# GNN edge kernel: one-hot tiles redistributed between ScalarE and VectorE, and the next pair's edge and target matmuls issued before the last look-up chunk

A Trainium2 kernel in raw Bass, reviewed for correctness before it was run.

## The reference

~~~python
import numpy as np
import jax
import jax.numpy as jnp
def _softmax(x, axis=-1):
    return jax.nn.softmax(x, axis=axis)
def _gelu(x):
    return jax.nn.gelu(x, approximate=True)
def _silu(x):
    return jax.nn.silu(x)
def _sigmoid(x):
    return jax.nn.sigmoid(x)
def _layernorm(x, axis=-1, eps=1e-05):
    m = jnp.mean(x, axis=axis, keepdims=True)
    v = jnp.var(x, axis=axis, keepdims=True)
    return (x - m) / jnp.sqrt(v + eps)
def _scatter_add(tgt, idx, src, axis=0):
    return tgt.at[idx].add(src)
def _segment_sum(src, seg, n):
    return jax.ops.segment_sum(src, seg, n)
kernel_name = 'mk_gnn_preln_d1_gnn_r8_3a1a56'
def setup_inputs(seed: int=0):
    np.random.seed(seed)
    _w = jnp.asarray
    def _rec_inputs():
        import jax
        import jax.numpy as jnp
        _gk = jax.random.key(seed)
        x = -0.0009044 + 1 * jax.random.normal(jax.random.fold_in(_gk, 1), (12500, 32), jnp.float32)
        src = jax.random.randint(jax.random.fold_in(_gk, 2), (400000,), 0, 12500, jnp.int32)
        dst = jax.random.randint(jax.random.fold_in(_gk, 3), (400000,), 0, 12500, jnp.int32)
        _o = jnp.argsort(dst, stable=True)
        src = src[_o]
        dst = dst[_o]
        edge_attr_32 = 0.000196303 + 1.00016 * jax.random.normal(jax.random.fold_in(_gk, 11), (400000, 32), jnp.float32)
        return (x, src, dst, edge_attr_32)
    x, src, dst, edge_attr_32 = _rec_inputs()
    def _L0_gnn_setup():
        import jax, jax.numpy as jnp
        import numpy as np
        N_NODES = 6250
        N_EDGES = 100000
        X_DIM = 32
        E_DIM = 32
        HID = 64
        OUT = 32
        key = jax.random.key(seed)
        ks = jax.random.split(key, 6)
        x = jax.random.normal(ks[0], (N_NODES, X_DIM), dtype=jnp.float32)
        edge_index = jax.random.randint(ks[1], (2, N_EDGES), 0, N_NODES, dtype=jnp.int64)
        edge_attr = jax.random.normal(ks[2], (N_EDGES, E_DIM), dtype=jnp.float32)
        in_dim = 2 * X_DIM + E_DIM
        W1 = jax.random.normal(ks[3], (in_dim, HID), dtype=jnp.float32) * (1.0 / np.sqrt(in_dim))
        b1 = jnp.zeros((HID,), dtype=jnp.float32)
        W2 = jax.random.normal(ks[4], (HID, OUT), dtype=jnp.float32) * (1.0 / np.sqrt(HID))
        b2 = jnp.zeros((OUT,), dtype=jnp.float32)
        return {'x': x, 'edge_index': edge_index, 'edge_attr': edge_attr, 'W1': W1, 'b1': b1, 'W2': W2, 'b2': b2}
    _L0_gnn_all = _L0_gnn_setup()
    _L0_gnn_in = {k: v for k, v in _L0_gnn_all.items() if k in ('W1', 'b1', 'W2', 'b2')}
    del _L0_gnn_all
    return {'x': x, 'src': src, 'dst': dst, 'edge_attr_32': edge_attr_32, 'L0_gnn_W1': _L0_gnn_in['W1'], 'L0_gnn_b1': _L0_gnn_in['b1'], 'L0_gnn_W2': _L0_gnn_in['W2'], 'L0_gnn_b2': _L0_gnn_in['b2']}
def reference(x, src, dst, edge_attr_32, L0_gnn_W1, L0_gnn_b1, L0_gnn_W2, L0_gnn_b2):
    import jax
    import jax.numpy as jnp
    def _L0_gnn_ref(x, edge_index, edge_attr, W1, b1, W2, b2):
        import jax, jax.numpy as jnp
        import numpy as np
        N_NODES = 6250
        N_EDGES = 100000
        X_DIM = 32
        E_DIM = 32
        HID = 64
        OUT = 32
        num_nodes = x.shape[0]
        rol, col = (edge_index[0], edge_index[1])
        e_feat = jnp.concatenate([x[rol], x[col], edge_attr], axis=-1)
        h = jax.nn.relu(e_feat @ W1 + b1)
        v = h @ W2 + b2
        x_cand = jax.ops.segment_max(v, col, num_segments=num_nodes)
        return jnp.maximum(x_cand, x[:, -v.shape[-1]:])
    edge_index = jnp.stack([src, dst])
    h = jnp.maximum(_layernorm(x, axis=-1), 0.0)
    x = x + _L0_gnn_ref(h, edge_index, edge_attr_32, L0_gnn_W1, L0_gnn_b1, L0_gnn_W2, L0_gnn_b2)
    return x
_drawn_inputs = setup_inputs
def setup_inputs(seed=0):
    import zlib
    import numpy as np
    out = dict(_drawn_inputs(seed))
    spreads = {'L0_gnn_b1': (0.0, 0.1), 'L0_gnn_b2': (0.0, 0.1)}
    factors = {}
    for name, (base, spread) in spreads.items():
        noise = np.random.default_rng([zlib.crc32(name.encode()), seed]).standard_normal(out[name].shape)
        drawn = base * np.exp(spread * noise) if base else spread * noise
        out[name] = jnp.asarray(drawn.astype(out[name].dtype))
    for name, factor in factors.items():
        out[name] = (out[name] * factor).astype(out[name].dtype)
    return out
~~~

## The kernel before

This version passed the check below.

Parts that the change does not touch are left out, as marked.

~~~python
from contextlib import ExitStack
import concourse.bass as bass
from concourse import mybir
F32, F32R, BF16 = mybir.dt.float32, mybir.dt.float32r, mybir.dt.bfloat16
I16, I32, U32 = mybir.dt.int16, mybir.dt.int32, mybir.dt.uint32
ALU = mybir.AluOpType
ACT = mybir.ActivationFunctionType
AX_X = mybir.AxisListType.X
N, E, F, HID = 12500, 400000, 32, 64
EPS = 1e-5
P = 128
D = 16
BIG = 1.5e38
A = 4
LANES = P // A
R = 16
BLK = LANES * R
AHEAD = 7
EARLY = 6
IX_AT = 4
LANE = E // A
STARTS = [a * LANE for a in range(A)]
PICKS = 4
GATHERS = R - PICKS
GATHERED = GATHERS * LANES
PICKED = PICKS * LANES
MINIS = 4
MINI = 2 * PICKED
SHORT_GATHERED = LANES
SHORT = BLK + SHORT_GATHERED + PICKED
SHORT_AT = (LANE - MINIS * MINI - SHORT) // (2 * BLK)
PAIRS = SHORT_AT + 1 + MINIS
assert LANES == F == 32 and E == A * LANE and SHORT_AT * 2 * BLK + SHORT + MINIS * MINI == LANE and SHORT_AT % 2 == 0
TURNS = -(-(SHORT_AT + 1) // AHEAD)
DOUBLE_TURNS = TURNS // 2
RING_PAIRS = TURNS * AHEAD
# ... lines 37 to 48 left out
WIDE = A * PICKED
PARTS = 2
BURST = 2
SLACK = 6
BURSTS = 2 * GATHERS // BURST
assert GATHERS % BURST == 0
assert BURSTS * BURST == 2 * GATHERS
FOLD = 4
SIDES = 2
FOLD_BITS, SIDE_BITS = FOLD.bit_length() - 1, SIDES.bit_length() - 1
WIDE_TILES = N // (SIDES * FOLD * P)
IN_WIDE = WIDE_TILES * SIDES * FOLD * P
LEFT = N - IN_WIDE
FOLD_TILES = -(-LEFT // (FOLD * P))
TILES = WIDE_TILES + FOLD_TILES
UNITS = WIDE_TILES * SIDES + FOLD_TILES
assert FOLD_TILES == 1 and LEFT % FOLD == 0 and FOLD == 1 << FOLD_BITS and SIDES == 1 << SIDE_BITS and FOLD * F == P and WIDE <= 512
CHUNK = [4, 3, 3, 3]
BY_DVE = [2, 0, 1, 1]
BY_ACT = [n - d for n, d in zip(CHUNK, BY_DVE)]
CHUNKS = len(CHUNK)
CHUNK_AT = [sum(CHUNK[:c]) for c in range(CHUNKS)]
ACT_AT = [sum(BY_ACT[:c]) for c in range(CHUNKS)]
ACT_ALL = sum(BY_ACT)
DVE_AT = [sum(d > 0 for d in BY_DVE[:c]) for c in range(CHUNKS)]
DVE_ALL = sum(d > 0 for d in BY_DVE)
RING = 2
RING_AT = [0, CHUNK[0], 0, CHUNK[0]]
RING_TILES = CHUNK[0] + CHUNK[1]
MASKS = 2
assert BURSTS < TILES and sum(CHUNK) == TILES and CHUNKS % RING == 0 and CHUNK[2] <= CHUNK[0] and CHUNK[3] <= CHUNK[1] and min(BY_ACT) > 0
NJ = -(-N // P)
NP = P * NJ
HB = 7
NHB = NJ // HB
QUAD = LANES * NJ
GROUP = LANES * HB
LAST_GROUP = N - (A - 1) * QUAD - (NHB - 1) * GROUP
FULL_Q, PART_K = LAST_GROUP // HB, LAST_GROUP % HB
FILL = GROUP - LAST_GROUP
assert HB * NHB == NJ and NHB % 2 == 0 and 0 < LAST_GROUP < GROUP and PART_K > 0
LEVELS = [(0, NHB - 3), (NHB - 3, NHB - 2), (NHB - 2, NHB - 1)]
SLOT_GROUPS = 2 * GATHERS // HB
PIECE = 112
SEARCH = 640
HALF = SEARCH // 2
BP, BT = 125, 5
BLOCKS = E // SEARCH
BE = BT * SEARCH
assert BP * BT == BLOCKS and BLOCKS * SEARCH == E
LOOK_UP = RING_TILES * 2 * WIDE + max(BY_ACT) * WIDE + 2 * GATHERED
GAP = NJ * F + 2 * UNITS * P + 2 * HALF - LOOK_UP
assert GAP > 0 and UNITS * PARTS * P >= (SEARCH + BE) * 3 // 2
RAW = 2 * GATHERS
RAW_PAIRS = 2
RAW_NORM = [3, 7]
CUT, CUT_BANKS = 512, 3
CUTS = -(-BE // CUT)
STAGED_FIRST = CUT_BANKS
TABLE_AT = [17, 18, 19, 22, 23, 24, 29]
CUT_UNITS = CUT // P
assert len(TABLE_AT) == CUTS == -(-UNITS // CUT_UNITS) and PARTS == 2
SQUARE_AT, STD_AT, WRITE_AT = 4, 6, 8
ZCOL = 1000
ZDMAS = E * F // (P * ZCOL)
CLEARS_IN_FLIGHT = 3
assert ZDMAS * P * ZCOL == E * F
LOW_TURNS = 5
LOW_ROWS = LOW_TURNS * P * ZCOL // F
# ... lines 118 to 120 left out
def cut_units(b):
    return slice(b * CUT_UNITS, min((b + 1) * CUT_UNITS, UNITS))
def wait(eng, sem, v):
    if not isinstance(v, int) or v > 0:
        eng.wait_ge(sem, v)
def build(nc, x, src, dst, edge_attr, W1, b1, W2, b2, out):
    ctx = ExitStack()
    with ctx:
        def sb(name, shape, dt=F32):
            return ctx.enter_context(nc.sbuf_tensor(name, shape, dt))
        def bank(name):
            return ctx.enter_context(nc.psum_tensor(name, [P, 512], F32))
        def sem(name):
            return ctx.enter_context(nc.semaphore(name))
        def dram(name, shape, dt=F32):
            return nc.dram_tensor(name, shape, dt, kind="Internal").ap()
# ... lines 137 to 142 left out
        with ExitStack() as set_up:
            x_sb = set_up.enter_context(nc.sbuf_tensor("x_sb", [P, NJ, F], F32))
            work = set_up.enter_context(nc.sbuf_tensor("work", [P, 2 * UNITS * P], F32))
            signs = set_up.enter_context(nc.sbuf_tensor("signs", [P, 2, 2, HALF], BF16))
            dst_i = set_up.enter_context(nc.sbuf_tensor("dst_i", [P, SEARCH + BE], I32))[0:BP]
            mask = set_up.enter_context(nc.sbuf_tensor("mask", [P, SEARCH + BE], BF16))[0:BP, 0:BE]
        with ExitStack() as look_ups:
            onehot = look_ups.enter_context(nc.sbuf_tensor("onehot", [P, RING_TILES, 2, WIDE], F32R))
            distance = look_ups.enter_context(nc.sbuf_tensor("distance", [P, max(BY_ACT), 2 * WIDE], BF16))
            src_t = look_ups.enter_context(nc.sbuf_tensor("src_t", [P, 2, GATHERED], F32))
            look_ups.enter_context(nc.sbuf_tensor("gap", [P, GAP], F32))
            table = look_ups.enter_context(nc.sbuf_tensor("table", [P, UNITS, PARTS, P], F32R))
        with ExitStack() as end:
            x_again = end.enter_context(nc.sbuf_tensor("x_again", [P, NJ, F], F32))
            out_sb = end.enter_context(nc.sbuf_tensor("out_sb", [P, NJ, F], F32))
        ctx.enter_context(nc.sbuf_tensor("kept", [P, LOOK_UP + GAP + UNITS * PARTS * P], F32))
# ... lines 159 to 173 left out
        B = A - 1
# ... lines 175 to 215 left out
        ps_layers = ctx.enter_context(nc.psum_tensor("ps_layers", [P, A, 512], F32))
# ... lines 217 to 222 left out
        FB = 2 * HB
# ... lines 224 to 293 left out
        X_LOADS = A + 4
        OUT_BATCHES = [slice(hb, hb + 2) for hb in range(0, NHB - 2, 2)] + [slice(hb, hb + 1) for hb in range(NHB - 2, NHB)]
        OUT_STORES = A * len(OUT_BATCHES) + 1
# ... lines 297 to 593 left out
        def _(act):
# ... lines 595 to 598 left out
            act.dma_start(bound_ix[:, :], bass.AP(dst.tensor, LANE - 1, [[LANE, B], [1, 1]]).bitcast(U32),
                          allow_slow_non_contiguous=True).then_inc(bounds_loaded, D)
            act.dma_start(bound_i[:, :], bass.AP(dst.tensor, LANE - 1, [[0, B], [LANE, B]]), allow_slow_non_contiguous=True).then_inc(bounds_loaded, D)
            def stage_edge(b):
                wait(act, mask_step, b - (CUT_BANKS - 1))
                at = cut(b)
                nc.scalar.copy(ps_cut[b % CUT_BANKS][0:BP, 0:at.stop - at.start],
                               dst_i[:, SEARCH - 1 + at.start:SEARCH - 1 + at.stop]).then_inc(edge_staged, 1)
            def stage_table(b):
                act.wait_ge(mask_step, CUTS)
                act.wait_ge(table_loaded, 2 * D)
                wait(act, table_cut, b - (CUT_BANKS - 1))
                at = cut_units(b)
                n = at.stop - at.start
# ... lines 613 to 615 left out
            for b in range(CUTS):
                wait(act, rise_cut, b - (CUT_BANKS - 1))
                at = cut(b)
                nc.scalar.copy(ps_cut[b % CUT_BANKS][0:BP, 0:at.stop - at.start], dst_i[:, at]).then_inc(before_staged, 1)
# ... lines 620 to 625 left out
            for j in range(NJ):
# ... lines 627 to 642 left out
                act.wait_ge(searched, j + 1)
                wait(act, counted, j * 2 - 2)
                nc.scalar.activation(signs[:, j % 2, :, :], found[:, :, 0:HALF], ACT.Sign, bias=below_node[:, j:j + 1], scale=-1.0,
                                     accum_out=above[:, j:j + 1]).then_inc(counted, 1)
# ... lines 647 to 651 left out
            act.wait_ge(weights_loaded, D * (3 * A + 5))
            def relu_pair(j, mini=False):
                wait(act, v_summed, j)
                rows, columns = (slice(0, HID), slice(0, MINI)) if mini else (slice(0, P), slice(0, BLK))
                for a in range(A):
                    act.wait_ge(hid_summed, j * A + (a + 1))
                    nc.scalar.activation(hid[rows, a, columns], ps_hid[a][rows, columns], ACT.Relu, bias=b1_col[rows, 0:1]).then_inc(hid_made, 1)
            def one_hot(j, slot, c):
                n = j * ACT_ALL + ACT_AT[c]
                before = BY_ACT[c - 1]
                for k in range(BY_ACT[c]):
                    i = CHUNK_AT[c] + BY_DVE[c] + k
                    wait(act, act_onehot_made, n + (min(k + 1, before) - before))
                    nc.scalar.activation(distance[:, k, :], picks[:, slot, 0, :, :].rearrange("p g w -> p (g w)"), ACT.Abs,
                                         bias=below_column[:, i:i + 1]).then_inc(distance_made, 1)
                wait(act, tiles_used, used_up_to(j, c - (RING - 1)))
                for k in range(BY_ACT[c]):
                    act.wait_ge(distance_made, n + (k + 1))
                    nc.scalar.activation(onehot[:, RING_AT[c] + BY_DVE[c] + k, :, :].rearrange("p g w -> p (g w)"),
                                         distance[:, k, :], ACT.Relu, bias=1.0, scale=-1.0).then_inc(act_onehot_made, 1)
            def pair(j, slot, turn, next_again=True, after_next=True, mini=False):
                relu_pair(j, mini)
                if next_again:
                    for c in range(2, CHUNKS):
                        one_hot(j + 2, slot, c)
                if after_next:
                    act.wait_ge(picks_loaded[1 - slot], turn * D + (2 + slot) * D)
                    one_hot(j + 3, 1 - slot, 0)
                    one_hot(j + 3, 1 - slot, 1)
            act.wait_ge(mask_written, 2 * D)
            act.wait_ge(table_step, 2 + SIDES * FOLD + PARTS)
            for j in range(2):
                act.wait_ge(picks_loaded[j], D)
                for c in range(CHUNKS):
                    one_hot(j, j, c)
            act.wait_ge(picks_loaded[0], 2 * D)
            one_hot(2, 0, 0)
            one_hot(2, 0, 1)
# ... lines 690 to 694 left out
            for j in range(SHORT_AT, PAIRS):
                pair(j, j % 2, j // 2, next_again=j + 2 < PAIRS, after_next=j + 3 < PAIRS, mini=j > SHORT_AT)
            act.wait_ge(onehot_made, PAIRS * DVE_ALL)
            act.wait_ge(side_found, PAIRS)
            act.wait_ge(dst_filled, 2 * PAIRS)
            for b, bank_ in enumerate(ps_floor):
                if b < A:
                    act.wait_ge(hid_made, A * PAIRS)
                if b == A:
                    act.wait_ge(max_scanned, 2 * PAIRS)
                nc.scalar.copy(bank_, h_sb[:, b * FB:(b + 1) * FB, :]).then_inc(floors_begun, 1)
            for groups in OUT_BATCHES:
# ... lines 707 to 712 left out
        def _(pe):
            for j in range(NJ):
                hb, k = j // HB, j % HB
                if k == 0 and hb:
                    pe.wait_ge(steps_made, (hb + 1) * BT)
                wait(pe, counted, j * 2 - 2)
                for t in range(BT):
                    if j == 0:
                        pe.wait_ge(rise_step, 2)
                        pe.wait_ge(steps_made, t + 1)
                        pe.wait_ge(hi_made, t + 1)
                    for half in range(2):
                        nc.tensor.matmul(ps_hid[j % 2 * 2 + half][:, 0:HALF + half], step[:, hb % 2, t, k * P:(k + 1) * P],
                                         rise_hi[:, t, half * HALF:(half + 1) * HALF + half], start=t == 0, stop=False)
                for t in range(BT):
                    if j == 0:
                        pe.wait_ge(lo_made, t + 1)
                    for half in range(2):
                        mm = nc.tensor.matmul(ps_hid[j % 2 * 2 + half][:, 0:HALF], step[:, hb % 2, t, k * P:(k + 1) * P],
                                              rise_lo[:, t, half * HALF:(half + 1) * HALF], start=False, stop=t == BT - 1)
                mm.then_inc(searched, 1)
            pe.wait_ge(weights_loaded, D * (3 * A + 5))
            pe.wait_ge(table_step, 2 + SIDES * FOLD + PARTS)
            def look_up(j, slot, c):
                if c == 0:
                    wait(pe, rows_masked, j * MASKS)
                if BY_DVE[c]:
                    pe.wait_ge(onehot_made, j * DVE_ALL + (DVE_AT[c] + 1))
                for t in range(CHUNK[c]):
                    if t == BY_DVE[c]:
                        pe.wait_ge(act_onehot_made, j * ACT_ALL + (ACT_AT[c] + BY_ACT[c]))
                    i = CHUNK_AT[c] + t
                    for side in range(SIDES if i < WIDE_TILES else 1):
                        last_tile = TILES - 1 if side == 0 else WIDE_TILES - 1
                        for part in range(PARTS):
                            for g in range(2):
                                mm = nc.tensor.matmul(ps_rows[g][side][:, 0:WIDE], table[:, i * SIDES + side, part, :],
                                                      onehot[:, RING_AT[c] + t, g, :],
                                                      start=(i + part == 0), stop=(i == last_tile and part == PARTS - 1))
                    mm.then_inc(tiles_used, 1)
            def layer_one(j, slot, ahead=True, short=False):
                wait(pe, max_scanned, j * 2)
                pe.wait_ge(onehot_made, j * DVE_ALL + (2 * DVE_ALL + 1 if ahead else (PAIRS - j) * DVE_ALL))
                pe.wait_ge(side_found, j + 2 if ahead else PAIRS)
                pe.wait_ge(dst_filled, j * 2 + 2 if ahead else PAIRS * 2)
                pe.wait_ge(ea_turned, j * 2 + 2)
                for g in range(2):
                    for a in range(A):
                        nc.tensor.matmul(ps_hid[a][g * HID:(g + 1) * HID, :], w_edge[chunk(a), :], ea_t[chunk(a), slot, g, :],
                                         start=True, stop=False)
                for g in range(2):
                    for a in range(A):
                        nc.tensor.matmul(ps_hid[a][g * HID:(g + 1) * HID, :], w_dst[chunk(a), :], dst_t[chunk(a), slot, g, :],
                                         start=False, stop=False)
                pe.wait_ge(src_turned, j * 2 + 2)
                gathered = [GATHERED, SHORT_GATHERED if short else GATHERED]
                for g in range(2):
                    for a in range(A):
                        nc.tensor.matmul(ps_hid[a][g * HID:(g + 1) * HID, 0:gathered[g]], w_src[chunk(a), :], src_t[chunk(a), g, 0:gathered[g]],
                                         start=False, stop=False)
                pe.wait_ge(rows_masked, j * MASKS + MASKS)
                for a in range(A):
                    for g in range(2):
                        mm = nc.tensor.matmul(ps_hid[a][g * HID:(g + 1) * HID, gathered[g]:gathered[g] + PICKED], w_src[:, :],
                                              picked_rows[:, slot, g, a * PICKED:(a + 1) * PICKED], start=False, stop=True)
                    mm.then_inc(hid_summed, 1)
            def layer_one_mini(j, slot, ahead, last=False):
                pe.wait_ge(max_scanned, j * 2 - 2 if last else j * 2)
                pe.wait_ge(onehot_made, j * DVE_ALL + (2 * DVE_ALL + 1) if ahead else PAIRS * DVE_ALL)
                pe.wait_ge(side_found, j + 2 if ahead else PAIRS)
                pe.wait_ge(dst_filled, j * 2 + 2 if ahead else PAIRS * 2)
                pe.wait_ge(ea_turned, j * 2 + 2)
                for a in range(A):
                    nc.tensor.matmul(ps_hid[a][0:HID, 0:MINI], w_edge[chunk(a), :], ea_t[chunk(a), slot, 0, 0:MINI], start=True, stop=False)
                for a in range(A):
                    nc.tensor.matmul(ps_hid[a][0:HID, 0:MINI], w_dst[chunk(a), :], dst_t[chunk(a), slot, 0, 0:MINI], start=False, stop=False)
                pe.wait_ge(rows_masked, j * MASKS + MASKS)
                for a in range(A):
                    for g in range(2):
                        mm = nc.tensor.matmul(ps_hid[a][0:HID, g * PICKED:(g + 1) * PICKED], w_src[:, :],
                                              picked_rows[:, slot, g, a * PICKED:(a + 1) * PICKED], start=False, stop=g == 1)
                    mm.then_inc(hid_summed, 1)
            def layer_two_mini(j, v, looked_up=False):
                if looked_up:
                    pe.wait_ge(rows_masked, PAIRS * MASKS)
                pe.wait_ge(hid_made, j * A + A)
                pe.sem_inc(layers_begun, 1)
                for a in range(A):
                    mm = nc.tensor.matmul(v[0][chunk(a), 0:MINI], w_out[0:HID, :], hid[0:HID, a, 0:MINI], start=True, stop=True)
                mm.then_inc(v_summed, 1)
            def layer_two(j, v=ps_v):
                pe.wait_ge(hid_made, j * A + A)
                pe.sem_inc(layers_begun, 1)
                for g in range(2):
                    for a in range(A):
                        mm = nc.tensor.matmul(v[g][chunk(a), :], w_out[g * HID:(g + 1) * HID, :], hid[g * HID:(g + 1) * HID, a, :],
                                              start=True, stop=True)
                mm.then_inc(v_summed, 1)
            def pair(j, slot, short=False, mini=False):
                if mini:
                    layer_one_mini(j, slot, True)
                else:
                    layer_one(j, slot, True, short)
                look_up(j + 2, slot, 0)
                if mini:
                    layer_two_mini(j, ps_v)
                else:
                    layer_two(j)
                for c in range(1, CHUNKS):
                    look_up(j + 2, slot, c)
            for j in range(2):
                for c in range(CHUNKS):
                    look_up(j, j, c)
            for j in range(2):
                pair(j, j)
            with pe.Fori(1, SHORT_AT // 2) as i:
                for slot in range(2):
                    pair(i * 2 + slot, slot)
            for j in range(SHORT_AT, PAIRS - 2):
                pair(j, j % 2, short=j == SHORT_AT, mini=j > SHORT_AT)
            for j in range(PAIRS - 2, PAIRS):
                layer_one_mini(j, j % 2, False, j == PAIRS - 1)
                layer_two_mini(j, ps_rows[j % 2], True)
        @block_.vector
        def _(dve):
            V = nc.vector
            V.memset(dst_i[0:1, 0:SEARCH], 0).then_inc(rise_step, 1)
            V.memset(rise_hi[:, :, SEARCH:SEARCH + 1], 1.0).then_inc(rise_step, 1)
            V.memset(wrapped[:, NHB - 1:NHB], float(E)).then_inc(packed_made, 1)
            V.memset(dst_t[:, 1, 1, BLK - 1:BLK], 0.0).then_inc(ends_set, 1)
            V.memset(max_t[:, 1, BLK - 1:BLK], -BIG).then_inc(ends_set, 1)
            V.memset(table_f[:, UNITS - 1, :], 0.0).then_inc(table_padded, 1)
            dve.wait_ge(numbers_made, 3)
            for a in range(A):
                V.tensor_scalar(node[chunk(a), :], node_i[chunk(a), :], float(a * (QUAD - GROUP)), None, ALU.add).then_inc(node_ready, 1)
            V.tensor_copy(column[:, :], column_i[:, :]).then_inc(table_step, 1)
            V.tensor_scalar(below_column[:, :], column_i[:, :], -1.0, None, ALU.mult).then_inc(table_step, 1)
            for q in range(FOLD):
                for side in range(SIDES):
                    V.memset(fold[q * F:(q + 1) * F, side:side + 1], float(side * FOLD + q)).then_inc(table_step, 1)
            dve.wait_ge(node_ready, A)
            V.tensor_scalar(below_node[:, :], node[:, :], -0.5, None, ALU.add).then_inc(node_ready, 1)
            V.tensor_copy(node_row[:, :], node_row_i).then_inc(ends_ready, 1)
            dve.wait_ge(dst_loaded, 4 * D)
# ... lines 857 to 860 left out
            def shift_ends(hb):
                V.tensor_scalar(ends_by[:, hb, :], ends[:, :], float(-hb * GROUP), None, ALU.add).then_inc(ends_ready, 1)
            def make_steps(hb):
                wait(dve, searched, (hb - 1) * HB)
                for t in range(BT):
                    V.tensor_scalar(step[:, hb % 2, t, :], node_row[:, :], ends_by[:, hb, t:t + 1], None, ALU.is_gt).then_inc(steps_made, 1)
            shift_ends(0)
            for b in range(CUTS):
# ... lines 869 to 890 left out
            dve.wait_ge(ln_step, 1)
            V.tensor_scalar(ps_mean, mean[:, :], 1.0 / F, None, ALU.mult).then_inc(ln_step, 1)
            dve.wait_ge(ln_step, 2)
            dve.wait_ge(ends_ready, 1)
# ... lines 895 to 912 left out
            dve.wait_ge(pick_step, 1)
            V.tensor_scalar(pick_split[:, 0, :], pick_16[:, :], FOLD_BITS + SIDE_BITS, None, ALU.logical_shift_right).then_inc(pick_step, 1)
            V.tensor_scalar(pick_split[:, 1, :], pick_16[:, :], SIDES * FOLD - 1, None, ALU.bitwise_and).then_inc(pick_step, 1)
            V.tensor_scalar(pick_change, pick_16[:, :], FOLD_BITS, None, ALU.logical_shift_right).then_inc(pick_step, 1)
            V.tensor_scalar(pick_left, pick_16[:, :], float(IN_WIDE), None, ALU.is_ge).then_inc(pick_step, 1)
            dve.wait_ge(pick_step, 4)
            V.scalar_tensor_tensor(out=pick_change, in0=pick_change, scalar=float(-(WIDE_TILES * P)), in1=pick_split[:, 0, :],
# ... lines 920 to 924 left out
            dve.wait_ge(pick_step, 8)
            V.tensor_scalar(pick_change, pick_16[:, :], (SIDES - 1) * FOLD, None, ALU.bitwise_and).then_inc(pick_step, 1)
            dve.wait_ge(pick_step, 9)
            V.tensor_tensor(pick_change, pick_change, pick_left, ALU.mult).then_inc(pick_step, 1)
# ... lines 929 to 1016 left out
            def one_hot(j, slot, c):
                wait(dve, tiles_used, used_up_to(j, c - (RING - 1)))
                for t in range(BY_DVE[c]):
                    compared = V.scalar_tensor_tensor(out=onehot[:, RING_AT[c] + t, :, :].rearrange("p g w -> p (g w)"),
                                                      in0=picks[:, slot, 0, :, :].rearrange("p g w -> p (g w)"),
                                                      scalar=column[:, CHUNK_AT[c] + t:CHUNK_AT[c] + t + 1],
                                                      in1=ps_hid[3][:, 0:1].broadcast_to([P, 2 * WIDE]), op0=ALU.is_equal, op1=ALU.bypass)
                compared.then_inc(onehot_made, 1)
            def find_side(j, slot):
                wait(dve, rows_masked, j * MASKS)
                V.scalar_tensor_tensor(out=of_side[:, :, :].rearrange("p g w -> p (g w)"), in0=picks[:, slot, 1, :, :].rearrange("p g w -> p (g w)"),
                                       scalar=fold[:, 0:1], in1=ps_hid[3][:, 0:1].broadcast_to([P, 2 * WIDE]),
                                       op0=ALU.is_equal, op1=ALU.bypass).then_inc(side_found, 1)
            def mask_rows(j, slot):
                wait(dve, hid_summed, j * A - A)
                dve.wait_ge(tiles_used, j * TILES + WIDE_TILES)
                for g in range(2):
                    V.scalar_tensor_tensor(out=picked_rows[:, slot, g, :], in0=picks[:, slot, 1, g, :], scalar=fold[:, 1:2],
                                           in1=ps_rows[g][1][:, 0:WIDE], op0=ALU.is_equal, op1=ALU.mult).then_inc(second_side, 1)
                dve.wait_ge(side_found, j + 1)
                dve.wait_ge(tiles_used, j * TILES + TILES)
                dve.wait_ge(second_side, j * 2 + 2)
                dve.sem_inc(sides_joined, 1)
                for g in range(2):
                    V.copy_predicated(picked_rows[:, slot, g, :], of_side[:, g, :], ps_rows[g][0][:, 0:WIDE]).then_inc(rows_masked, 1)
            def turn_src(j, k, turn, last=False):
                wait(dve, hid_summed, j * A)
                for g in range(2):
                    if last and g == 1:
# ... lines 1046 to 1050 left out
            def turn_edges(j, slot, loaded):
                wait(dve, hid_summed, j * A - A)
                dve.wait_ge(ea_loaded[slot], loaded)
                for h in range(2):
                    V.transpose(of_half(ea_t[:, slot, :, :], h), ea_in[:, slot, h, :, :]).then_inc(ea_turned, 1)
            def fill_dst(j, slot, loaded, masks, through, columns=(BLK, BLK), before=(BLK, BLK)):
                dve.wait_ge(first_loaded[slot], loaded)
                dve.wait_ge(mask_loaded[slot], masks)
                wait(dve, hid_made, through * A)
                wait(dve, dst_filled, j * 2)
                for h in range(2):
                    V.transpose(of_half(ps_first, h), first_in[:, slot, h, :, :]).then_inc(first_turned, 1)
                dve.wait_ge(first_turned, j * 2 + 2)
                state = dst_t[:, 1 - slot, len(before) - 1, before[-1] - 1:before[-1]]
                for g, n in enumerate(columns):
                    wait(dve, dst_filled, j * 2 + g)
                    V.tensor_tensor_scan(dst_t[:, slot, g, 0:n], mask_in[:, slot, g, 0:n], ps_first[:, g, 0:n], state,
                                         ALU.min, ALU.max).then_inc(dst_filled, 2 // len(columns))
                    state = dst_t[:, slot, g, n - 1:n]
            def find_max(j, slot, stored, v=ps_v, columns=(BLK, BLK), before=(BLK, BLK)):
                dve.wait_ge(v_summed, j + 1)
                if stored is not None:
                    dve.wait_ge(max_stored[slot], stored)
                wait(dve, max_turned, j * 2)
                state = max_t[:, len(before) - 1, before[-1] - 1:before[-1]]
                for g, n in enumerate(columns):
                    wait(dve, max_scanned, j * 2 + g)
                    V.tensor_tensor_scan(max_t[:, g, 0:n], mask_in[:, slot, g, 0:n], v[g][:, 0:n], state,
                                         ALU.min, ALU.max).then_inc(max_scanned, 2 // len(columns))
                    state = max_t[:, g, n - 1:n]
                dve.wait_ge(max_scanned, j * 2 + 2)
                for h in range(2):
                    V.transpose(max_out[:, slot, h, :, :], of_half(max_t[:, :, :], h)).then_inc(max_turned, 1)
            def place_last():
                n = 5 * NHB + 4
                by_k = [t[:, :].rearrange("p (g k) -> p g k", k=HB) for t in (last, first)]
                V.tensor_scalar(by_k[0][:, :, 0:HB - 1], by_k[1][:, :, 1:HB], -1.0, None, ALU.add).then_inc(place_step, 1)
                V.tensor_scalar(edge_columns(last), wrapped[:, :], -1.0, None, ALU.add).then_inc(place_step, 1)
                n += 2
                dve.wait_ge(place_step, n)
                V.tensor_scalar(tmp[:, :], last[:, :], -1.0, float(E), ALU.mult, ALU.add).then_inc(place_step, 1)
                n += 1
                dve.wait_ge(place_step, n)
                V.tensor_tensor(tmp[:, :], tmp[:, :], empty[:, :], ALU.mult).then_inc(place_step, 1)
                n += 1
                dve.wait_ge(place_step, n)
                V.tensor_tensor(gather_at[:, :], last[:, :], tmp[:, :], ALU.add).then_inc(place_step, 1)
                n += 1
                dve.wait_ge(place_step, n)
                V.tensor_copy(gather_ix[:, :], gather_at[:, :]).then_inc(gather_staged, 1)
            def find_levels():
                n = 0
                V.tensor_copy(in_lane[:, :], last[:, :]).then_inc(level_step, 1)
                n += 1
                for a in range(1, A):
                    dve.wait_ge(level_step, n)
                    V.tensor_scalar(tmp[:, :], last[:, :], float(STARTS[a]), float(LANE), ALU.is_ge, ALU.mult).then_inc(level_step, 1)
                    dve.wait_ge(level_step, n + 1)
                    V.tensor_tensor(in_lane[:, :], in_lane[:, :], tmp[:, :], ALU.subtract).then_inc(level_step, 1)
# ... lines 1110 to 1118 left out
            def find_need():
                dve.wait_ge(level_loaded, D)
                V.tensor_reduce(need[:, :], level_row[:, :].rearrange("o (p l) -> o l p", l=len(LEVELS)), AX_X, ALU.max).then_inc(need_step, 1)
                dve.wait_ge(need_step, 1)
                V.tensor_scalar(need_tail[:, :], need[:, :], float(SHORT_AT * 2 * BLK), float(PAIRS), ALU.is_ge, ALU.mult).then_inc(need_step, 1)
                dve.wait_ge(need_step, 2)
                V.tensor_scalar(need[:, :], need[:, :], 1.0 / (2 * BLK), 2.0, ALU.mult, ALU.add).then_inc(need_step, 1)
                dve.wait_ge(need_step, 3)
                V.tensor_tensor(need[:, :], need[:, :], need_tail[:, :], ALU.max).then_inc(need_step, 1)
                dve.wait_ge(need_step, 4)
                V.tensor_scalar(need[:, :], need[:, :], float(PAIRS), None, ALU.min).then_inc(need_step, 1)
                dve.wait_ge(need_step, 5)
                V.tensor_copy(need_i[:, :], need[:, :]).then_inc(need_made, 1)
            def compare_bounds():
# ... lines 1133 to 1135 left out
                dve.wait_ge(bound_step, 2)
                V.tensor_scalar(same_node[:, :], same_node[:, :], bound_node[:, 0:1], None, ALU.is_equal).then_inc(bound_step, 1)
                dve.wait_ge(bound_step, 3)
                V.tensor_scalar(same_node[:, :], same_node[:, :], 2 * BIG, -BIG, ALU.mult, ALU.add).then_inc(bound_step, 1)
            dve.wait_ge(mask_written, 2 * D)
            dve.wait_ge(table_step, 2 + SIDES * FOLD + PARTS)
            dve.wait_ge(counted, 2 * NJ)
            dve.wait_ge(picks_loaded[0], D)
            made = [c for c in range(CHUNKS) if BY_DVE[c]]
            for c in made:
# ... lines 1146 to 1148 left out
            mask_rows(0, 0)
            dve.wait_ge(picks_loaded[1], D)
            for c in made:
                one_hot(1, 1, c)
            find_side(1, 1)
            place_last()
            find_levels()
            compare_bounds()
            dve.wait_ge(raw_step, 8 * RAW_PAIRS)
            turn_src(0, 0, 0)
            dve.wait_ge(ends_set, 2)
            dve.wait_ge(onehot_made, 2 * DVE_ALL)
            dve.wait_ge(side_found, 2)
            turn_edges(0, 0, D)
            fill_dst(0, 0, D, D, 0)
            def pair(j, k, turn, stored, before_last=False):
                slot = k % 2
                of_slot = turn * AHEAD + k // 2
                of_next = of_slot + slot
                dve.wait_ge(picks_loaded[slot], of_slot * D + 2 * D)
                one_hot(j + 2, slot, 0)
                mask_rows(j + 1, 1 - slot)
                turn_edges(j + 1, 1 - slot, of_next * D + D)
                fill_dst(j + 1, 1 - slot, of_next * D + D, of_next * D + D, j + 1)
                one_hot(j + 2, slot, 2)
                find_max(j, slot, stored)
                one_hot(j + 2, slot, 3)
                find_side(j + 2, slot)
                turn_src(j + 1, (k + 1) % (2 * AHEAD), turn + (k + 1) // (2 * AHEAD))
            def tail_pair(j):
                slot = j % 2
                dve.wait_ge(picks_loaded[slot], (j // 2 + 2) * D)
                one_hot(j + 2, slot, 0)
                mask_rows(j + 1, 1 - slot)
                turn_edges(j + 1, 1 - slot, moved_up_to(j + 1))
                fill_dst(j + 1, 1 - slot, moved_up_to(j + 1), ((j + 1) // 2 + 1) * D, j + 1, columns_of(j + 1), columns_of(j))
                one_hot(j + 2, slot, 2)
                find_max(j, slot, moved_up_to(j - 2), columns=columns_of(j), before=columns_of(j - 1))
                one_hot(j + 2, slot, 3)
                find_side(j + 2, slot)
                if j + 3 == PAIRS:
                    dve.wait_ge(onehot_made, PAIRS * DVE_ALL)
                    dve.wait_ge(side_found, PAIRS)
                    fill_dst(j + 2, slot, moved_up_to(j + 2), ((j + 2) // 2 + 1) * D, j + 1, columns_of(j + 2), columns_of(j + 1))
                if j + 1 <= SHORT_AT:
                    turn_src(j + 1, (j + 1) % (2 * AHEAD), (j + 1) // (2 * AHEAD), j + 1 == SHORT_AT)
            for k in range(2 * AHEAD):
                pair(k, k, 0, k // 2 * D if k >= 2 else None)
                if k == 1:
                    find_need()
            with dve.Fori(1, DOUBLE_TURNS - 1) as i:
                for k in range(2 * AHEAD):
                    pair(i * (2 * AHEAD) + k, k, i, i * (AHEAD * D) + k // 2 * D)
            for j in range((DOUBLE_TURNS - 1) * 2 * AHEAD, PAIRS - 2):
# ... lines 1203 to 1225 left out
            dve.wait_ge(carry_loaded, D)
            V.tensor_scalar(fixed[:, :], carry[:, 0, :], same_node[:, 0:1], None, ALU.min).then_inc(bound_step, 1)
            for a in range(1, B):
                n += 1
# ... lines 1230 to 1243 left out
_INS = ['x', 'src', 'dst', 'edge_attr_32', 'L0_gnn_W1', 'L0_gnn_b1', 'L0_gnn_W2', 'L0_gnn_b2']
_OUTS = [((N, F), 'float32')]
def kernel(**inputs):
# ... lines 1247 to 1252 left out
    for name in _INS:
        a = _np.ascontiguousarray(inputs[name])
        arrays[f"in_{name}_dram"] = a
        args.append(nc.dram_tensor(f"in_{name}_dram", a.shape, _mybir.dt.from_np(a.dtype), kind="ExternalInput").ap())
    for i, (shape, dtype) in enumerate(_OUTS):
        dt = _mybir.dt.from_np(_np.dtype(dtype))
        args.append(nc.dram_tensor(f"out_{i}_dram", shape, dt, kind="ExternalOutput").ap())
# ... lines 1260 to 1264 left out
~~~

## The change

The change keeps TensorE busy across the boundary between pairs. `layer_one` is split into `sums_free`, `edges`, `targets` and `sources`, and the edge and target parts of pair j+1 are issued before the last look-up chunk of pair j+2. VectorE's two early one-hot tiles move from chunk 0 to chunk 1, so ScalarE makes all of chunk 0 and VectorE starts each pair with `mask_rows` and `turn_edges`. VectorE's one-hots then run only in the window between the relu of pair j and the first hidden sums of pair j+1.

~~~diff
--- before.py
+++ after.py
@@ -63,9 +63,9 @@
 TILES = WIDE_TILES + FOLD_TILES
 UNITS = WIDE_TILES * SIDES + FOLD_TILES
 assert FOLD_TILES == 1 and LEFT % FOLD == 0 and FOLD == 1 << FOLD_BITS and SIDES == 1 << SIDE_BITS and FOLD * F == P and WIDE <= 512
 CHUNK = [4, 3, 3, 3]
-BY_DVE = [2, 0, 1, 1]
+BY_DVE = [0, 2, 1, 1]
 BY_ACT = [n - d for n, d in zip(CHUNK, BY_DVE)]
 CHUNKS = len(CHUNK)
 CHUNK_AT = [sum(CHUNK[:c]) for c in range(CHUNKS)]
 ACT_AT = [sum(BY_ACT[:c]) for c in range(CHUNKS)]
@@ -732,14 +732,14 @@
                                               rise_lo[:, t, half * HALF:(half + 1) * HALF], start=False, stop=t == BT - 1)
                 mm.then_inc(searched, 1)
             pe.wait_ge(weights_loaded, D * (3 * A + 5))
             pe.wait_ge(table_step, 2 + SIDES * FOLD + PARTS)
-            def look_up(j, slot, c):
+            def look_up(j, slot, c, tiles=None):
                 if c == 0:
                     wait(pe, rows_masked, j * MASKS)
-                if BY_DVE[c]:
-                    pe.wait_ge(onehot_made, j * DVE_ALL + (DVE_AT[c] + 1))
-                for t in range(CHUNK[c]):
+                for t in range(CHUNK[c]) if tiles is None else tiles:
+                    if BY_DVE[c] and t == 0:
+                        pe.wait_ge(onehot_made, j * DVE_ALL + (DVE_AT[c] + 1))
                     if t == BY_DVE[c]:
                         pe.wait_ge(act_onehot_made, j * ACT_ALL + (ACT_AT[c] + BY_ACT[c]))
                     i = CHUNK_AT[c] + t
                     for side in range(SIDES if i < WIDE_TILES else 1):
@@ -749,22 +749,27 @@
                                 mm = nc.tensor.matmul(ps_rows[g][side][:, 0:WIDE], table[:, i * SIDES + side, part, :],
                                                       onehot[:, RING_AT[c] + t, g, :],
                                                       start=(i + part == 0), stop=(i == last_tile and part == PARTS - 1))
                     mm.then_inc(tiles_used, 1)
-            def layer_one(j, slot, ahead=True, short=False):
-                wait(pe, max_scanned, j * 2)
-                pe.wait_ge(onehot_made, j * DVE_ALL + (2 * DVE_ALL + 1 if ahead else (PAIRS - j) * DVE_ALL))
+            def sums_free(j, ahead=True, last=False):
+                wait(pe, max_scanned, j * 2 - 2 if last else j * 2)
+                pe.wait_ge(onehot_made, j * DVE_ALL + 2 * DVE_ALL if ahead else PAIRS * DVE_ALL)
                 pe.wait_ge(side_found, j + 2 if ahead else PAIRS)
                 pe.wait_ge(dst_filled, j * 2 + 2 if ahead else PAIRS * 2)
+            def edges(j, slot, mini=False):
                 pe.wait_ge(ea_turned, j * 2 + 2)
-                for g in range(2):
+                columns = MINI if mini else BLK
+                for g in range(1 if mini else 2):
                     for a in range(A):
-                        nc.tensor.matmul(ps_hid[a][g * HID:(g + 1) * HID, :], w_edge[chunk(a), :], ea_t[chunk(a), slot, g, :],
+                        nc.tensor.matmul(ps_hid[a][g * HID:(g + 1) * HID, 0:columns], w_edge[chunk(a), :], ea_t[chunk(a), slot, g, 0:columns],
                                          start=True, stop=False)
-                for g in range(2):
+            def targets(j, slot, mini=False):
+                columns = MINI if mini else BLK
+                for g in range(1 if mini else 2):
                     for a in range(A):
-                        nc.tensor.matmul(ps_hid[a][g * HID:(g + 1) * HID, :], w_dst[chunk(a), :], dst_t[chunk(a), slot, g, :],
+                        nc.tensor.matmul(ps_hid[a][g * HID:(g + 1) * HID, 0:columns], w_dst[chunk(a), :], dst_t[chunk(a), slot, g, 0:columns],
                                          start=False, stop=False)
+            def sources(j, slot, short=False):
                 pe.wait_ge(src_turned, j * 2 + 2)
                 gathered = [GATHERED, SHORT_GATHERED if short else GATHERED]
                 for g in range(2):
                     for a in range(A):
@@ -775,18 +780,9 @@
                     for g in range(2):
                         mm = nc.tensor.matmul(ps_hid[a][g * HID:(g + 1) * HID, gathered[g]:gathered[g] + PICKED], w_src[:, :],
                                               picked_rows[:, slot, g, a * PICKED:(a + 1) * PICKED], start=False, stop=True)
                     mm.then_inc(hid_summed, 1)
-            def layer_one_mini(j, slot, ahead, last=False):
-                pe.wait_ge(max_scanned, j * 2 - 2 if last else j * 2)
-                pe.wait_ge(onehot_made, j * DVE_ALL + (2 * DVE_ALL + 1) if ahead else PAIRS * DVE_ALL)
-                pe.wait_ge(side_found, j + 2 if ahead else PAIRS)
-                pe.wait_ge(dst_filled, j * 2 + 2 if ahead else PAIRS * 2)
-                pe.wait_ge(ea_turned, j * 2 + 2)
-                for a in range(A):
-                    nc.tensor.matmul(ps_hid[a][0:HID, 0:MINI], w_edge[chunk(a), :], ea_t[chunk(a), slot, 0, 0:MINI], start=True, stop=False)
-                for a in range(A):
-                    nc.tensor.matmul(ps_hid[a][0:HID, 0:MINI], w_dst[chunk(a), :], dst_t[chunk(a), slot, 0, 0:MINI], start=False, stop=False)
+            def sources_mini(j, slot):
                 pe.wait_ge(rows_masked, j * MASKS + MASKS)
                 for a in range(A):
                     for g in range(2):
                         mm = nc.tensor.matmul(ps_hid[a][0:HID, g * PICKED:(g + 1) * PICKED], w_src[:, :],
@@ -807,32 +803,43 @@
                     for a in range(A):
                         mm = nc.tensor.matmul(v[g][chunk(a), :], w_out[g * HID:(g + 1) * HID, :], hid[g * HID:(g + 1) * HID, a, :],
                                               start=True, stop=True)
                 mm.then_inc(v_summed, 1)
-            def pair(j, slot, short=False, mini=False):
+            def pair(j, slot, short=False, mini=False, next_mini=False, ahead=True):
                 if mini:
-                    layer_one_mini(j, slot, True)
+                    sources_mini(j, slot)
                 else:
-                    layer_one(j, slot, True, short)
+                    sources(j, slot, short)
                 look_up(j + 2, slot, 0)
                 if mini:
                     layer_two_mini(j, ps_v)
                 else:
                     layer_two(j)
-                for c in range(1, CHUNKS):
+                for c in range(1, CHUNKS - 1):
                     look_up(j + 2, slot, c)
+                sums_free(j + 1, ahead)
+                edges(j + 1, 1 - slot, next_mini)
+                targets(j + 1, 1 - slot, next_mini)
+                look_up(j + 2, slot, CHUNKS - 1)
             for j in range(2):
                 for c in range(CHUNKS):
                     look_up(j, j, c)
+            sums_free(0)
+            edges(0, 0)
+            targets(0, 0)
             for j in range(2):
                 pair(j, j)
             with pe.Fori(1, SHORT_AT // 2) as i:
                 for slot in range(2):
                     pair(i * 2 + slot, slot)
             for j in range(SHORT_AT, PAIRS - 2):
-                pair(j, j % 2, short=j == SHORT_AT, mini=j > SHORT_AT)
+                pair(j, j % 2, short=j == SHORT_AT, mini=j > SHORT_AT, next_mini=True, ahead=j + 3 < PAIRS)
             for j in range(PAIRS - 2, PAIRS):
-                layer_one_mini(j, j % 2, False, j == PAIRS - 1)
+                if j == PAIRS - 1:
+                    sums_free(j, False, True)
+                    edges(j, j % 2, True)
+                    targets(j, j % 2, True)
+                sources_mini(j, j % 2)
                 layer_two_mini(j, ps_rows[j % 2], True)
         @block_.vector
         def _(dve):
             V = nc.vector
@@ -1164,24 +1171,26 @@
             def pair(j, k, turn, stored, before_last=False):
                 slot = k % 2
                 of_slot = turn * AHEAD + k // 2
                 of_next = of_slot + slot
-                dve.wait_ge(picks_loaded[slot], of_slot * D + 2 * D)
-                one_hot(j + 2, slot, 0)
                 mask_rows(j + 1, 1 - slot)
                 turn_edges(j + 1, 1 - slot, of_next * D + D)
+                dve.wait_ge(picks_loaded[slot], of_slot * D + 2 * D)
+                dve.wait_ge(hid_made, j * A + A)
+                one_hot(j + 2, slot, 1)
                 fill_dst(j + 1, 1 - slot, of_next * D + D, of_next * D + D, j + 1)
                 one_hot(j + 2, slot, 2)
                 find_max(j, slot, stored)
                 one_hot(j + 2, slot, 3)
                 find_side(j + 2, slot)
                 turn_src(j + 1, (k + 1) % (2 * AHEAD), turn + (k + 1) // (2 * AHEAD))
             def tail_pair(j):
                 slot = j % 2
-                dve.wait_ge(picks_loaded[slot], (j // 2 + 2) * D)
-                one_hot(j + 2, slot, 0)
                 mask_rows(j + 1, 1 - slot)
                 turn_edges(j + 1, 1 - slot, moved_up_to(j + 1))
+                dve.wait_ge(picks_loaded[slot], (j // 2 + 2) * D)
+                dve.wait_ge(hid_made, j * A + A)
+                one_hot(j + 2, slot, 1)
                 fill_dst(j + 1, 1 - slot, moved_up_to(j + 1), ((j + 1) // 2 + 1) * D, j + 1, columns_of(j + 1), columns_of(j))
                 one_hot(j + 2, slot, 2)
                 find_max(j, slot, moved_up_to(j - 2), columns=columns_of(j), before=columns_of(j - 1))
                 one_hot(j + 2, slot, 3)
~~~

## The check

The check is the build for the chip, then a run in the instruction-level simulator with its race detector on. The run must end, and the outputs must be finite and agree with the reference within bounds. The ways it can end:

A. it passes
B. a data race: two accesses to the same memory (SBUF, PSUM or DRAM) that nothing orders, a PSUM bank conflict among them
C. a semaphore race: a wait that different increments can meet, or an increment or clear that is not ordered with a wait and can change what the wait sees
D. deadlock or hang: instructions wait on each other for ever, whether the build finds the cycle, the simulator stops, or the run times out
E. NaN or inf turns up in an output or on the way
F. wrong values: finite, but they differ from the reference by more than the check allows
G. a read of memory that was never written or still holds another tile's data, or an access out of bounds
H. the build refuses the kernel: no space, an operand or instruction that the hardware rules do not allow, or a check of the builder such as low-precision accumulation
I. the chip stops the program with an error

## The review, before the run

**Constants.** SHORT_AT = 96, PAIRS = 101, TILES = 13, UNITS = 25. BY_ACT becomes [4, 1, 2, 2], ACT_AT [0, 4, 5, 7] and DVE_AT [0, 0, 1, 2]. ACT_ALL stays 9 and DVE_ALL stays 3.

**SBUF overlay.** `max(BY_ACT)` rises from 3 to 4, so LOOK_UP = 7168 + 2048 + 768 = 9984 words and GAP = 10176 − 9984 = 192 > 0. `table` stays in place. `src_t` moves to words 9216–9984 and now overlaps `signs` (from 9536). VectorE passes `dve.wait_ge(counted, 2 * NJ)` before any `turn_src`. `distance` extends further over `work`, but ScalarE waits for the full `table_step` first. Both are safe as far as the shown code goes.

**`distance` slots.** At c=0, `before` is 2, so k=0 waits n−1 and k=1..3 wait n. At c=1, `before` is 4, so k=0 waits n−3. All correct.

**PE waits in `look_up`.** Of the one-hot waits, chunk 0 takes only the ScalarE one, at t=0. Chunk 1 waits `onehot_made` at t=0 and ScalarE at t=2. These counts are right.

**Hidden-sum banks.** `sums_free(j+1)` waits for `max_scanned` 2j+2, `onehot_made` 3(j+3), `side_found` j+3 and `dst_filled` 2j+4. VectorE's pair j produces all of them without needing PE work after that point: chunk 3's one-hot needs only `look_up(j+2, 1)`. `layer_two` has already waited for the relu of pair j. The next VectorE read of `ps_hid[3]` follows `dve.wait_ge(hid_made, j * A + A)`. PE against VectorE and ScalarE is ordered.

**`ea_t`, `dst_t`, `picked_rows`.** Their writers wait on `hid_summed` or `hid_made`, which cover the earlier `edges`, `targets` and `sources` of the same slot. Safe.

**Tail.** j=98 uses `ahead=False` and asks for 303, 101 and 202. `tail_pair(98)` supplies them, including `fill_dst(100)`. Pair 99's edges are issued in pair 98. Pair 100's edges follow `layer_two_mini(99)` with `max_scanned` 198. Mini widths match, and the short pair keeps full-width edges as before. No cycle found.

**Least trusted: `one_hot(j + 2, slot, 1)` directly before `fill_dst(j + 1, ...)` on VectorE.** The one-hot reads `in1=ps_hid[3][:, 0:1].broadcast_to(...)`. `fill_dst` then transposes into `ps_first`.

Eight PSUM banks hold four `ps_rows` and four `ps_hid`, so `ps_first` must share `ps_hid`. `ps_v` cannot include bank 3, because `layer_two(j)` was already unordered with the chunk 2 one-hot. That puts `ps_first` over bank 3, column 0 included. Its definition is not shown, so this is an inference.

Before the change, `onehot_made` 3j+7 gated `layer_one(j)`, which led to `hid_made`, which `fill_dst` awaited. `mask_rows` also waited on later VectorE completions in between.

Now the one-hot runs after `hid_made` (j+1)·A. `fill_dst` waits only for `first_loaded`, `mask_loaded`, that same `hid_made`, and `dst_filled` 2(j+1). All of these can be met before the one-hot finishes. The read and the following PSUM write therefore have no semaphore between them, in every pair.

The kernel guards this same pair of accesses elsewhere. `dve.wait_ge(onehot_made, 2 * DVE_ALL)` precedes the first `fill_dst`, and `dve.wait_ge(onehot_made, PAIRS * DVE_ALL)` precedes the last. ScalarE also guards write-after-read on its own `distance` slots. This suggests that the detector does not accept issue order alone. If it does accept a same-engine read followed by a write, this version passes.

**Numerics.** The same 0/1 one-hots and the same accumulation order within each PSUM group. A bf16 distance of at least 1 stays at least 1.

Chances: A 37, B 49, C 2, D 5, E 1, F 2, G 2, H 1, I 1.

Forecast: B.

## The result

The version failed with a data race.

~~~text
RaceCondition: Single-core race (core 0)
WRITE(ps_layers) without proper synchronization with prior op READ(ps_layers) which is DVE instruction #341, but this WRITE is only synchronized with DVE instructions through #335.
Prior Instruction I-10522 : DVE TensorScalarPtr out=[dt.float32r@onehot_set+5120:[[7168, 128], [1, 1024]]] in=[dt.int16@picks_set:[[4096, 128], [1, 1024]], dt.float32@column_set+5:[[13, 128], [1, 1]], dt.float32@ps_layers_set+1536:[[2048, 128], [0, 1024]]] op0=AluOpType.is_equal reverse0=False op1=AluOpType.bypass reverse1=False apply_transpose=False is_tensor_scalar_addr=False is_scalar_tensor_tensor=True is_tensor_tensor_scan=False negate_second_output=False  update:S[onehot_made]++1
Current Instruction I-10527 : DVE StreamTranspose wait:S[dst_filled]>=2 out=[dt.float32@ps_layers_set+1024:[[2048, 128], [1, 16], [32, 32]]] in=[dt.float32@rows_in_set+3072:[[6144, 128], [1, 512]]]  update:S[first_turned]++1
~~~

## The repair

A later version passed the same check. Against the failing version:

~~~diff
--- before.py
+++ after.py
@@ -1171,31 +1171,33 @@
             def pair(j, k, turn, stored, before_last=False):
                 slot = k % 2
                 of_slot = turn * AHEAD + k // 2
                 of_next = of_slot + slot
                 mask_rows(j + 1, 1 - slot)
                 turn_edges(j + 1, 1 - slot, of_next * D + D)
                 dve.wait_ge(picks_loaded[slot], of_slot * D + 2 * D)
                 dve.wait_ge(hid_made, j * A + A)
                 one_hot(j + 2, slot, 1)
+                dve.wait_ge(onehot_made, j * DVE_ALL + 2 * DVE_ALL + 1)
                 fill_dst(j + 1, 1 - slot, of_next * D + D, of_next * D + D, j + 1)
                 one_hot(j + 2, slot, 2)
                 find_max(j, slot, stored)
                 one_hot(j + 2, slot, 3)
                 find_side(j + 2, slot)
                 turn_src(j + 1, (k + 1) % (2 * AHEAD), turn + (k + 1) // (2 * AHEAD))
             def tail_pair(j):
                 slot = j % 2
                 mask_rows(j + 1, 1 - slot)
                 turn_edges(j + 1, 1 - slot, moved_up_to(j + 1))
                 dve.wait_ge(picks_loaded[slot], (j // 2 + 2) * D)
                 dve.wait_ge(hid_made, j * A + A)
                 one_hot(j + 2, slot, 1)
+                dve.wait_ge(onehot_made, j * DVE_ALL + 2 * DVE_ALL + 1)
                 fill_dst(j + 1, 1 - slot, moved_up_to(j + 1), ((j + 1) // 2 + 1) * D, j + 1, columns_of(j + 1), columns_of(j))
                 one_hot(j + 2, slot, 2)
                 find_max(j, slot, moved_up_to(j - 2), columns=columns_of(j), before=columns_of(j - 1))
                 one_hot(j + 2, slot, 3)
                 find_side(j + 2, slot)
                 if j + 3 == PAIRS:
                     dve.wait_ge(onehot_made, PAIRS * DVE_ALL)
                     dve.wait_ge(side_found, PAIRS)
                     fill_dst(j + 2, slot, moved_up_to(j + 2), ((j + 2) // 2 + 1) * D, j + 1, columns_of(j + 2), columns_of(j + 1))
~~~

## Which parts matter

Each of these was run through the same check:

- only the part of the repair at lines 1180 to 1180 (from `fill_dst(j + 1, 1 - slot, of_next * D + D, of_next * D + D, j + 1)`) of the failing version: failed with a data race, as before
- only the part of the repair at lines 1193 to 1193 (from `fill_dst(j + 1, 1 - slot, moved_up_to(j + 1), ((j + 1) // 2 + 1) * D, `) of the failing version: failed with a data race, as before

## Why

The fault is in both VectorE loop bodies. `one_hot(j + 2, slot, 1)` now stands directly before `fill_dst(j + 1, ...)`, and nothing orders the read in the first against the write in the second.

**The two accesses.**
- The one-hot names `in1=ps_hid[3][:, 0:1].broadcast_to([P, 2 * WIDE])`. The tool shows this read at `ps_layers_set+1536`, which is bank 3, column 0.
- The write is a transpose into `ps_first`. It starts at `ps_layers_set+1024` with pattern `[1, 16], [32, 32]`.
- 1536 = 1024 + 16 · 32, so the transpose writes the very word that the one-hot reads.

**Which trip.**
- The write carries `wait:S[dst_filled]>=2`. That is `wait(dve, dst_filled, j * 2)` with `fill_dst`'s j equal to 1, so the caller is `pair` with j = 0.
- The prior op uses column 5 and output offset 5120. `CHUNK_AT[1] + 1` is 5 and `(RING_AT[1] + 1)` · 1024 is 5120, so it is the second VectorE tile of chunk 1.

**Why nothing orders them.**
- Before the transposes, `fill_dst(1, ...)` waits for `first_loaded`, `mask_loaded`, `hid_made` at 4 and `dst_filled` at 2.
- The new `dve.wait_ge(hid_made, j * A + A)` has already met `hid_made` at 4 before the one-hot. `dst_filled` at 2 comes from `fill_dst(0, ...)`. The other two come from loads.
- None of the four implies that the one-hot has completed.
- The tool says the write is synchronized only through #335, and the one-hot is #341. Counting back over VectorE's datapath instructions gives two one-hots, two transposes and two `copy_predicated`. #335 is then the second multiply in `mask_rows`, which `dve.wait_ge(second_side, j * 2 + 2)` awaits. The numbering rule is not shown, so this match is only consistent.

**What ordered them before.**
- The early one-hots were chunk 0 and came first in `pair`. They raised `onehot_made` to 3j + 7.
- `layer_one(j)` waited for that value, then came `hid_summed`, the relu and `hid_made`, which `fill_dst` awaits.
- In `pair` the early one-hots also came before `mask_rows`, whose `dve.wait_ge(second_side, j * 2 + 2)` awaits a later VectorE instruction and so covered them too.
- The change moved the one-hot behind `hid_made` and behind `mask_rows`, so neither of these covers it any longer. `sums_free` accordingly dropped the `+ 1`.
- Putting the `+ 1` back would not help. In PE order `sums_free(j)` precedes `sources(j)`. In VectorE order the wait for `hid_made` precedes the one-hot. PE would wait for a one-hot that waits for the relu of sums PE has not yet made (by reading, not run).

**Why the other one-hots are safe.** Those of chunks 2 and 3, and `find_side`, also read bank 3. `sums_free(j + 1)` waits for `onehot_made` 3j + 9 and `side_found` j + 3, so the next `hid_made` covers them before the next `fill_dst`. In the last `tail_pair`, where `fill_dst(j + 2, ...)` follows in the same body, the direct waits for `onehot_made` and `side_found` cover them.

**The repair.** It adds `dve.wait_ge(onehot_made, j * DVE_ALL + 2 * DVE_ALL + 1)` before `fill_dst`, in `pair` and in `tail_pair`. Chunk 1 of pair j + 2 brings `onehot_made` to 3(j + 2) + 1 = 3j + 7, exactly the awaited value. The increment sits on the last compare, so VectorE waits for the completion itself. This creates a real order and does not merely quiet the check.

Both lines are needed. With only the one in `pair`, or only the one in `tail_pair`, the check still fails with a data race. The repair contains nothing else.

The messages of those two partial runs are not shown. That each stops at the body left unguarded is inferred.

## On a chip

Probably only the checker objects; no chip run is shown. By the code, the one-hot uses `op1=ALU.bypass`, so the value read from bank 3 should not reach the result, and the version before passed with other data there. The Trainium skill's page "VectorE: DVE Perf Modes" says that the next operation starts once the pipe is empty, but also that one which is not held starts earlier, so the page does not by itself order this pair. The same-engine stale read it measures is a read after a write, not this write after a read.

## The review in hindsight

The review forecast B and named the exact pair of accesses. The deciding step was to list what `fill_dst` waits for and to see that `hid_made` (j+1)·A is already met before the moved one-hot, so that no wait implies its completion.

It inferred from the bank count that `ps_first` covers bank 3, column 0. The tool confirms this: the write starts at element 1024 and reaches 1536.

It also read correctly that `dve.wait_ge(onehot_made, 2 * DVE_ALL)` and `dve.wait_ge(onehot_made, PAIRS * DVE_ALL)` guard the same two accesses elsewhere. Those lines were the strongest evidence that issue order on one engine would not satisfy the detector. They could have carried more weight against the 37 left on A.

## What to carry to other kernels

When an instruction moves past a wait, list every ordering that the old position gave it, including chains that left the engine and came back through others. Here a write after a read on one engine had been ordered through TensorE and ScalarE, and also through the `second_side` wait in `mask_rows`, and the move lost both. A dummy operand is still an access: the race detector counts the read even where the operation bypasses its value. If a loop body and its tail copy both hold the moved sequence, check each on its own: here both needed the wait, as the two partial runs show.
